# A change to a kernel

A Trainium2 kernel in raw Bass. Each change is traced through the code before it is run; then its result is given, and at the end why.

## The inputs

From the reference program:

~~~python
kernel_name = 'mk_xattn_ffn_d1_seqx_r4_555d32'
~~~

The reference program's inputs, by name, type and shape:

~~~text
x: float32 [4, 512, 512]
ctx_512: float32 [4, 512, 128]
L0_xattn_Wq: float32 [128, 128]
L0_xattn_Wk: float32 [128, 128]
L0_xattn_gamma_raw: float32 []
L0_ffn_gate_w: float32 [8, 512]
L0_ffn_w1: float32 [8, 352, 512]
L0_ffn_w2: float32 [8, 512, 352]
L0_ffn_w3: float32 [8, 352, 512]
L0_ffn_sw1: float32 [352, 512]
L0_ffn_sw2: float32 [512, 352]
L0_ffn_sw3: float32 [352, 512]
L0_ffn_expert_bias: float32 [8]
~~~

## The kernel

This version passes the check below. Parts that the changes do not touch are left out, as marked.

~~~python
from contextlib import ExitStack
import concourse.bass as bass
from concourse import mybir
ALU = mybir.AluOpType
ACT = mybir.ActivationFunctionType
AX = mybir.AxisListType
F32 = mybir.dt.float32
BF16 = mybir.dt.bfloat16
U32 = mybir.dt.uint32
I32 = mybir.dt.int32
P = 128
NB = 4
N = 512
D = 512
DC = 128
TOK = NB * N
TB = N // P
NT = NB * TB
DK = D // P
E = 8
HID = 352
HC = [(c, min(P, HID - c)) for c in range(0, HID, P)]
NH = len(HC)
TOPK_ATT = int(N * 0.3)
ROUNDS = (TOPK_ATT - 1) // 8
SIM_SCALE = 1.0 / (32.0 ** 0.5 * 4.0)
EPS = 1e-5
NEG = -3.0e38
GUESS = (0.35, 0.52, 0.70)
COUNTS = 3
AIM = float(TOPK_ATT - 4)
LEAST, MOST = float(TOPK_ATT - 8), float(TOPK_ATT - 1)
SLOTS = 2
REGION = TOK + P
U = 4
V = 8
OUT_BANK = (6, 4, 5, 0)
ID = 2
NR = -(-(TOK * SLOTS // P + E - 1) // V) * V
IDLE = NR - TOK * SLOTS // P
ROWS = E * REGION + IDLE * P
NPAD = E + IDLE
def xattn_moe_kernel(nc, x, ctxT, wqT, wkT, gamma, gate_wT, w1T, w3T, w2T, sw1T, sw3T, sw2T, bias, out):
    xs_dram = nc.dram_tensor("xs_sorted", (ROWS, D + ID), BF16, kind="Internal").ap()
    ro_dram = nc.dram_tensor("routed_out", (TOK * SLOTS + NPAD * P, D), BF16, kind="Internal").ap()
    with ExitStack() as ctx:
        def sb(name, shape, dt=F32):
            return ctx.enter_context(nc.sbuf_tensor(name, shape, dt))
        def sem(name):
            return ctx.enter_context(nc.semaphore(name))
        bank = [ctx.enter_context(nc.psum_tensor(f"bank{i}", [P, 512], F32)) for i in range(8)]
# ... lines 52 to 64 left out
        S = sb("S", [P, 2, TB, N])
        A = sb("A", [P, TB, N])
# ... lines 67 to 79 left out
        before = sb("before", [P, P], BF16)
# ... lines 81 to 151 left out
        def bf(v, shape_from, **kw):
            return v.bitcast(BF16).rearrange(shape_from, **kw)
# ... lines 154 to 174 left out
        sim_mm = sem("sim_mm")
        sim_sb = sem("sim_sb")
        sig_done = sem("sig_done")
        masked = sem("masked")
# ... lines 179 to 182 left out
        found_done = sem("found_done")
        flag_mm = sem("flag_mm")
# ... lines 185 to 201 left out
        rank_mm = sem("rank_mm")
        pos_done = sem("pos_done")
        xs_done = sem("xs_done")
        scat = [sem(f"scat{i}") for i in range(2 * SLOTS)]
# ... lines 206 to 233 left out
        dve_step = sem("dve_step")
# ... lines 235 to 265 left out
            def load(t, u):
                row = sp.value_load(rowtab[0:1, bass.ds(t, 1)], min_val=0, max_val=ROWS - P)
                sp.dma_start(xin[:, u, :], xs_dram[bass.ds(row, P), :]).then_inc(xin_in[u], 16)
# ... lines 269 to 280 left out
                    sp.wait_ge(so_mm, NT)
                if g == NT // 2:
                    sp.wait_ge(rg_mm, NR)
                sp.dma_start(back[g // (NT // 2)][:, g % (NT // 2):g % (NT // 2) + 2, :, :],
                             ro_v[:, g:g + 2, :, :]).then_inc(back_in[h], 16)
            for h in range(NT // 2):
                sp.wait_ge(comb, 2 * h + 2)
                sp.dma_start(out_v[:, 2 * h:2 * h + 2, :], xr[:, 2 * h:2 * h + 2, :]).then_inc(stored, 16)
            sp.wait_ge(stored, 16 * NT // 2)
        @block.gpsimd
        def _(pool):
            g_ = nc.gpsimd
            g_.memset(ident[:, :], 0.0).then_inc(const_base, 1)
            g_.memset(before[:, :], 1.0).then_inc(const_base, 1)
            g_.memset(tri8[:, :, :], 1.0).then_inc(const_base, 1)
            g_.memset(zrow[:, 0:D], 0.0).then_inc(zero_set, 1)
            g_.iota(zrow[:, D:D + ID * NPAD].bitcast(U32), [[P, NPAD]], base=TOK * SLOTS, channel_multiplier=1).then_inc(zero_set, 1)
            g_.iota(ids[:, :, :], [[SLOTS * P, NT], [1, SLOTS]], base=0, channel_multiplier=SLOTS).then_inc(zero_set, 1)
            g_.memset(onesb[:, :], 1.0).then_inc(consts, 1)
            g_.memset(mhalf[:, :], -0.5).then_inc(consts, 1)
            g_.memset(half[:, :], 0.5).then_inc(consts, 1)
            for u in range(V):
                g_.memset(place8[:, u:u + 1], float(E ** u)).then_inc(consts, 1)
            g_.memset(onef[:, :], 1.0).then_inc(consts, 1)
            g_.iota(iota8[:, :], [[1, E]], base=0, channel_multiplier=0,
                    allow_small_or_imprecise_dtypes=True).then_inc(consts, 1)
            g_.iota(iotap[:, :], [[0, 1]], base=0, channel_multiplier=1,
                    allow_small_or_imprecise_dtypes=True).then_inc(consts, 1)
            g_.iota(ebase[:, :], [[REGION, E]], base=0, channel_multiplier=0,
                    allow_small_or_imprecise_dtypes=True).then_inc(consts, 1)
            g_.iota(k128[:, :], [[P, TOK // P]], base=0, channel_multiplier=0,
                    allow_small_or_imprecise_dtypes=True).then_inc(consts, 1)
            g_.iota(tnum[:, :], [[1, NR]], base=0, channel_multiplier=0,
                    allow_small_or_imprecise_dtypes=True).then_inc(consts, 1)
            pool.wait_ge(const_base, 3)
            g_.affine_select(out=ident[:, :], in_=ident[:, :], compare_op=ALU.not_equal, fill=1.0,
                             base=0, pattern=[[-1, P]], channel_multiplier=1).then_inc(consts, 1)
            g_.affine_select(out=before[:, :], in_=before[:, :], compare_op=ALU.is_gt, fill=0.0,
                             base=0, pattern=[[1, P]], channel_multiplier=-1).then_inc(consts, 1)
            g_.affine_select(out=tri8[:, :, :], in_=tri8[:, :, :], compare_op=ALU.is_ge, fill=0.0,
                             base=0, pattern=[[1, E], [-1, E]], channel_multiplier=0).then_inc(consts, 1)
            def deviation(b):
                pool.wait_ge(var_s, b + 1)
                g_.tensor_tensor(sds[:, :], mvs[:, :, 1], half[:, :], ALU.pow).then_inc(std_s, 1)
            def inverse1(b):
                pool.wait_ge(var1, b + 1)
                g_.tensor_tensor(rs[:, b * TB:(b + 1) * TB], ve[:, b * TB:(b + 1) * TB], mhalf[:, :], ALU.pow).then_inc(rstd1, 1)
            def inverse2(b):
                pool.wait_ge(var2, b + 1)
                g_.tensor_tensor(rs2[:, :], ve2[:, :], mhalf[:, :], ALU.pow).then_inc(rstd2, 1)
            def weights(e):
                pool.dma_start(ew1[:, e, :], w1T[e]).then_inc(experts_in, 16)
                pool.dma_start(ew3[:, e, :], w3T[e]).then_inc(experts_in, 16)
                for c, (h0, hn) in enumerate(HC):
                    pool.dma_start(ew2[0:hn, e, c * D:(c + 1) * D], w2T[e, h0:h0 + hn, :]).then_inc(experts_in, 16)
            deviation(0)
            inverse1(0)
            inverse1(1)
            deviation(1)
            for b in range(NB):
                for e in range(b * E // NB, (b + 1) * E // NB):
                    weights(e)
                inverse2(b)
                if b == 0:
                    inverse1(2)
                    inverse1(3)
                pool.wait_ge(pos_done, b + 1)
                for i in range(TB):
                    g = b * TB + i
                    for k in range(SLOTS):
                        pool.wait_ge(xs_done, g * SLOTS + k + 1)
                        g_.tensor_copy(xs[:, g % 2, k, D:D + ID].bitcast(U32), ids[:, g, k:k + 1]).then_inc(id_set, 1)
                        pool.wait_ge(id_set, g * SLOTS + k + 1)
                        g_.indirect_dma_start(
                            xs_dram, bass.IndirectOffsetOnAxis(posu[:, g, k:k + 1], 0),
                            xs[:, g % 2, k, :], None).then_inc(scat[g % 2 * SLOTS + k], 16)
                if b + 2 < NB:
                    deviation(b + 2)
            pool.wait_ge(zero_set, 3)
            pool.wait_ge(pad_idx, 1)
            for e in range(E):
                g_.indirect_dma_start(xs_dram, bass.IndirectOffsetOnAxis(padu[:, e:e + 1], 0),
                                      zrow[:, ID * e:ID * e + D + ID], None).then_inc(pad_out, 16)
            for t in range(NR):
                pool.wait_ge(ro_sb, t + 1)
                g_.indirect_dma_start(ro_dram, bass.IndirectOffsetOnAxis(rid[:, t % V:t % V + 1], 0),
                                      osb[:, t % U, :], None).then_inc(ro_out[t % U], 16)
        @block.scalar
        def _(act):
            def qk_copy(b):
                for j, (dst, n) in enumerate(((qT, 0), (kT, 1))):
                    act.wait_ge(qk_mm, 2 * b + j + 1)
                    nc.scalar.copy(dst[:, :], bank[n][:, :]).then_inc(qk_sb, 1)
            def sim_copy(b):
                for i in range(TB):
                    g = b * TB + i
                    act.wait_ge(sim_mm, g + 1)
                    if b >= 2:
                        act.wait_ge(masked, (b - 1) * TB)
                    nc.scalar.copy(S[:, b % 2, i, :], bank[i % 2][:, :]).then_inc(sim_sb, 1)
            def sigmoids(b):
                if b >= 1:
                    act.wait_ge(at_mm, b * TB)
                    act.wait_ge(v_done, b * TB)
                for i in range(TB):
                    act.wait_ge(sim_sb, b * TB + i + 1)
                    nc.scalar.activation(A[:, i, :], S[:, b % 2, i, :], ACT.Sigmoid, scale=SIM_SCALE).then_inc(sig_done, 1)
            def norm1(b):
                act.wait_ge(coef1, b + 1)
                for i in range(TB):
                    v = xr[:, b * TB + i, :]
                    nc.scalar.activation(v, v, ACT.Identity, bias=cfb[:, b * TB + i:b * TB + i + 1],
                                         scale=cfa[:, b * TB + i:b * TB + i + 1]).then_inc(xln, 1)
            def count_guesses(b):
                act.wait_ge(guesses, b + 1)
                for j in range(3):
                    for i in range(TB):
                        if b * 3 * TB + j * TB + i >= 1:
                            act.wait_ge(signs, b * 3 * TB + j * TB + i)
                        nc.scalar.activation(junka[:, :], S[:, b % 2, i, :], ACT.Sign, bias=ntg[:, b % 2, j, i:i + 1],
                                             accum_out=sgn[:, b % 2, j, i:i + 1]).then_inc(signs, 1)
            def norm2(b):
                act.wait_ge(coef2, b + 1)
                if b >= 1:
                    act.wait_ge(xs_done, b * TB * SLOTS)
                    act.wait_ge(yt_mm, b * TB)
                for i in range(TB):
                    nc.scalar.activation(y[:, i, :], xr[:, b * TB + i, :], ACT.Identity,
                                         bias=nm2[:, i:i + 1], scale=rs2[:, i:i + 1]).then_inc(y_done, 1)
            def yt_copy(b):
                if b >= 2:
                    act.wait_ge(u_mm, NH * (b - 1))
                for i in range(TB):
                    act.wait_ge(yt_mm, b * TB + i + 1)
                    nc.scalar.copy(yT[:, b % 2, :, i * P:(i + 1) * P],
                                   bank[2 + i % 2][:, :].rearrange("p (c t) -> p c t", c=DK)).then_inc(yt_sb, 1)
            def scores(b):
                act.wait_ge(logit_mm, (b + 1) * TB)
                if b >= 1:
                    act.wait_ge(pos_done, b)
                nc.scalar.activation(sc[:, :, :], bank[7][:, 0:TB * E].rearrange("p (t e) -> p t e", e=E),
                                     ACT.Sigmoid).then_inc(score_done, 1)
            def scaled(b):
                act.wait_ge(gates, b + 1)
                for i in range(TB):
                    g = b * TB + i
                    for k in range(SLOTS):
                        if g >= 2:
                            act.wait_ge(scat[g % 2 * SLOTS + k], 16 * (g // 2))
                        nc.scalar.activation(xs[:, g % 2, k, 0:D], y[:, i, :], ACT.Copy,
                                             scale=gate[:, k, i:i + 1]).then_inc(xs_done, 1)
            def silu_shared(b, c):
                n, hn = b * NH + c, HC[c][1]
                act.wait_ge(g_mm, n + 1)
                if n >= 2:
                    act.wait_ge(hsh_done, n - 1)
                nc.scalar.activation(sil[0:hn, n % 2, :], bank[4][0:hn, :], ACT.Silu).then_inc(sil_done, 1)
            act.wait_ge(small_in, 48)
            nc.scalar.activation(gam[:, 1:2], gam[:, 0:1], ACT.Sigmoid).then_inc(gamma_sig, 1)
            qk_copy(0)
            sim_copy(0)
            count_guesses(0)
            sigmoids(0)
            norm1(0)
            qk_copy(1)
            sim_copy(1)
            norm1(1)
            count_guesses(1)
            for b in range(NB):
                if b >= 1:
                    silu_shared(b - 1, 0)
                norm2(b)
                yt_copy(b)
                scores(b)
                if b >= 1:
                    silu_shared(b - 1, 1)
                if b + 2 < NB:
                    qk_copy(b + 2)
                    sim_copy(b + 2)
                if b >= 1:
                    silu_shared(b - 1, 2)
                scaled(b)
                if b + 1 < NB:
                    sigmoids(b + 1)
                if b == 0:
                    norm1(2)
                    norm1(3)
                if b + 2 < NB:
                    count_guesses(b + 2)
            for c in range(NH):
                silu_shared(NB - 1, c)
            def silu_routed(t, u):
                act.wait_ge(rg_mm, t + 1)
                nc.scalar.activation(rsil[:, u % 2, :], bank[u % 2][:, 0:HID], ACT.Silu).then_inc(rs_done, 1)
            def out_routed(t, u):
                act.wait_ge(ro_mm, t + 1)
                nc.scalar.copy(osb[:, u % U, :], bank[6][:, :]).then_inc(ro_sb, 1)
            def step(it, u, first=False, second=False):
                t, v = it * U + u, (u - 1) % U
                if not first or u >= 2:
                    act.wait_ge(rh_done, t - 1)
                silu_routed(t, u)
                if first and u == 0:
                    return
                if u == 0 and not second:
                    act.wait_ge(ro_out[v], it * 16 - 16)
                elif u >= 1 and not first:
                    act.wait_ge(ro_out[v], it * 16)
                out_routed(t - 1, v)
            for u in range(U):
                step(0, u, first=True)
            for u in range(U):
                step(1, u, second=True)
            with act.Fori(2, NR // U) as it:
                for u in range(U):
                    step(it, u)
            act.wait_ge(ro_out[U - 1], 16 * (NR // U - 1))
            out_routed(NR - 1, U - 1)
        @block.tensor
        def _(pe):
            def project(b):
                if b == 0:
                    pe.wait_ge(qkw_in, 32)
                pe.wait_ge(ctx_in[b], 16)
                for j, w in enumerate((wq, wk)):
                    if b >= 1:
                        pe.wait_ge(sim_sb, (b - 1) * TB + 3 + j)
                    nc.tensor.matmul(bank[j][:, :], w[:, :], hT[:, b % 2, :], start=True, stop=True).then_inc(qk_mm, 1)
            def similarity(b):
                pe.wait_ge(qk_sb, 2 * b + 2)
                for i in range(TB):
                    if i >= 2:
                        pe.wait_ge(sim_sb, b * TB + i - 1)
                    nc.tensor.matmul(bank[i % 2][:, :], qT[:, i * P:(i + 1) * P], kT[:, :],
                                     start=True, stop=True).then_inc(sim_mm, 1)
            def turn_a(b):
                pe.wait_ge(masked, (b + 1) * TB)
                for i in range(TB):
                    if i >= 2:
                        pe.wait_ge(x2_done, b * TB + i - 1)
                    elif b >= 1:
                        pe.wait_ge(yt_sb, (b - 1) * TB + 3 + i)
                    for j in range(TB):
                        mm = nc.tensor.transpose(bank[2 + i % 2][:, j * P:(j + 1) * P],
                                                 A[:, j, i * P:(i + 1) * P], ident[:, :])
                    mm.then_inc(at_mm, 1)
            def turn_y(b, i):
                pe.wait_ge(y_done, b * TB + i + 1)
                if i < 2:
                    pe.wait_ge(x2_done, b * TB + 3 + i)
                else:
                    pe.wait_ge(yt_sb, b * TB + i - 1)
                for c in range(DK):
                    mm = nc.tensor.transpose(bank[2 + i % 2][:, c * P:(c + 1) * P],
                                             y[:, i, c * P:(c + 1) * P], ident[:, :])
                mm.then_inc(yt_mm, 1)
            def logits(b, i):
                if b >= 1 and i == 0:
                    pe.wait_ge(pos_done, b)
                pe.wait_ge(yt_sb, b * TB + i + 1)
                for c in range(DK):
                    mm = nc.tensor.matmul(bank[7][:, i * E:(i + 1) * E], yT[:, b % 2, c, i * P:(i + 1) * P],
                                          gw[:, c, :], start=(c == 0), stop=(c == DK - 1))
                mm.then_inc(logit_mm, 1)
            def ranks(b):
                pe.wait_ge(sel_done, b + 1)
                o = TB * E
                for i in range(TB):
                    for j in range(i + 1):
                        nc.tensor.matmul(bank[7][:, o + i * E:o + (i + 1) * E], (before if j == i else onesb)[:, :],
                                         Mb[:, j, :], start=(j == 0), stop=(j == i))
                for j in range(TB):
                    mm = nc.tensor.matmul(bank[7][:, 2 * o:2 * o + E], onesb[:, :], Mb[:, j, :],
                                          start=(j == 0), stop=(j == TB - 1))
                mm.then_inc(rank_mm, 1)
            def shared_g(b, c):
                h0, hn = HC[c]
                n = b * NH + c
                if n == 0:
                    pe.wait_ge(shared_in, 16 * (2 + NH))
                if n >= 1:
                    pe.wait_ge(sil_done, n)
                if c == 0 and b >= 1:
                    pe.wait_ge(so_add, b * TB)
                for k in range(DK):
                    mm = nc.tensor.matmul(bank[4][0:hn, :], sw1[:, k, h0:h0 + hn], yT[:, b % 2, k, :],
                                          start=(k == 0), stop=(k == DK - 1))
                mm.then_inc(g_mm, 1)
            def shared_u(b, c):
                h0, hn = HC[c]
                n = b * NH + c
                if n >= 1:
                    pe.wait_ge(hsh_done, n)
                for k in range(DK):
                    mm = nc.tensor.matmul(bank[5][0:hn, :], sw3[:, k, h0:h0 + hn], yT[:, b % 2, k, :],
                                          start=(k == 0), stop=(k == DK - 1))
                mm.then_inc(u_mm, 1)
            def shared_out(b):
                pe.wait_ge(hsh_done, (b + 1) * NH)
                for i in range(TB):
                    for c, (h0, hn) in enumerate(HC):
                        mm = nc.tensor.matmul(bank[OUT_BANK[i]][:, :], hsh[0:hn, c, i * P:(i + 1) * P],
                                              sw2[0:hn, c, :], start=(c == 0), stop=(c == NH - 1))
                    mm.then_inc(so_mm, 1)
            def flag_sum(b):
                pe.wait_ge(found_done, b + 1)
                nc.tensor.matmul(bank[7][0:1, 2 * TB * E + E:2 * TB * E + E + 1], found[:, :], onef[:, :],
                                 start=True, stop=True).then_inc(flag_mm, 1)
            project(0)
            pe.wait_ge(const_dve, 1)
            pe.wait_ge(consts, 12 + V)
            similarity(0)
            project(1)
            similarity(1)
            flag_sum(0)
            for b in range(NB):
                turn_a(b)
                if b >= 1:
                    shared_g(b - 1, 0)
                turn_y(b, 0)
                for i in range(1, TB):
                    turn_y(b, i)
                    logits(b, i - 1)
                logits(b, TB - 1)
                if b >= 1:
                    shared_u(b - 1, 0)
                    shared_g(b - 1, 1)
                ranks(b)
                if b + 2 < NB:
                    project(b + 2)
                    similarity(b + 2)
                if b >= 1:
                    shared_u(b - 1, 1)
                    shared_g(b - 1, 2)
                    shared_u(b - 1, 2)
                    shared_out(b - 1)
                if b + 1 < NB:
                    flag_sum(b + 1)
            for c in range(NH):
                shared_g(NB - 1, c)
                shared_u(NB - 1, c)
            shared_out(NB - 1)
            def turn_x(it, u):
                pe.wait_ge(xin_in[u % U], it * (16 * V // U) + 16 * (u // U + 1))
                for c in range(DK):
                    mm = nc.tensor.transpose(bank[2 + u % 2][:, :].bitcast(BF16)[:, c * P:(c + 1) * P],
                                             xin[:, u % U, c * P:(c + 1) * P], identb[:, :])
                mm.then_inc(rx_mm, 1)
            def up(e, w, dst, u):
                for k in range(DK):
                    mm = nc.tensor.matmul(dst[:, 0:HID], xT[:, u % 2, k, :], w[:, e, k * HID:(k + 1) * HID],
                                          start=(k == 0), stop=(k == DK - 1))
                return mm
            def turn_h(u):
                for c in range(NH):
                    mm = nc.tensor.transpose(bank[7][:, :].bitcast(BF16)[:, c * P:(c + 1) * P],
                                             rh[:, u % 2, c * P:(c + 1) * P], identb[:, :])
                mm.then_inc(rt_mm, 1)
            def down(e):
                for c, (h0, hn) in enumerate(HC):
                    mm = nc.tensor.matmul(bank[6][:, :], rhT[0:hn, c, :], ew2[0:hn, e, c * D:(c + 1) * D],
                                          start=(c == 0), stop=(c == NH - 1))
                mm.then_inc(ro_mm, 1)
            words_of = [pe.alloc_register(f"experts{j}") for j in range(NR // V)]
            def experts():
                w = pe.snap(words_of[0], min_val=0, max_val=E ** V - 1)
                return [(w >> 3 * u) & (E - 1) for u in range(V)]
            def step(it, u, e1, e, first=False, last=False):
                t = it * V + u
                if not last:
                    if not first or u >= 1:
                        pe.wait_ge(rx_sb, t)
                    turn_x(it, u + 1)
                pe.wait_ge(rx_sb, t + 1)
                if not first or u >= 2:
                    pe.wait_ge(rs_done, t - 1)
                up(e, ew1, bank[u % 2], u).then_inc(rg_mm, 1)
                if not first or u >= 1:
                    pe.wait_ge(rh_done, t)
                    if not first or u >= 2:
                        pe.wait_ge(rt_sb, t - 1)
                    turn_h(u - 1)
                up(e, ew3, bank[4 + u % 2], u).then_inc(ru_mm, 1)
                if not first or u >= 1:
                    pe.wait_ge(rt_sb, t)
                    if not first or u >= 2:
                        pe.wait_ge(ro_sb, t - 1)
                    down(e1)
            before_last = pe.alloc_register("last_expert")
            def turn(it, first=False, last=False):
                e1 = None if first else pe.snap(before_last, min_val=0, max_val=E - 1)
                for u, e in enumerate(experts()):
                    step(it, u, e1, e, first=first, last=last and u == V - 1)
                    e1 = e
                pe.reg_alu(before_last, words_of[0], 3 * (V - 1), ALU.logical_shift_right)
                for j in range(NR // V - 1):
                    pe.reg_mov(words_of[j], words_of[j + 1])
            pe.wait_ge(experts_in, 16 * E * (2 + NH))
# ... lines 679 to 683 left out
            turn_x(0, 0)
            turn(0, first=True)
            with pe.Fori(1, NR // V - 1) as it:
                turn(it)
            turn(NR // V - 1, last=True)
            t = NR
            pe.wait_ge(rh_done, t)
# ... lines 691 to 705 left out
        def _(dve):
            steps = [0]
            def mark(ins):
                steps[0] += 1
                return ins.then_inc(dve_step, 1)
            def settle():
                dve.wait_ge(dve_step, steps[0])
            v_ = nc.vector
            def stats1(b):
                dve.wait_ge(x_in[b], 16)
                o = slice(b * TB, (b + 1) * TB)
                for i in range(TB):
                    mark(v_.bn_stats(bn[:, i, :], xr[:, b * TB + i, :]))
                settle()
                for i in range(TB):
                    mark(v_.bn_aggr(mv[:, b * TB + i, :], bn[:, i, :]))
                settle()
                v_.tensor_scalar(ve[:, o], mv[:, o, 1], EPS, None, ALU.add).then_inc(var1, 1)
            def coefficients1(b):
                dve.wait_ge(rstd1, b + 1)
                o = slice(b * TB, (b + 1) * TB)
                mark(v_.tensor_scalar(cfa[:, o], rs[:, o], gam[:, 2:3], None, ALU.mult))
                settle()
                mark(v_.scalar_tensor_tensor(cfb[:, o], cfa[:, o], -1.0, mv[:, o, 0], ALU.mult, ALU.mult))
                settle()
                v_.tensor_scalar(cfa[:, o], cfa[:, o], 1.0, None, ALU.add).then_inc(coef1, 1)
            def search_start(b):
                for i in range(TB):
                    dve.wait_ge(sim_sb, b * TB + i + 1)
                    mark(v_.bn_stats(bns[:, i, :], S[:, b % 2, i, :]))
                settle()
                for i in range(TB - 1):
                    mark(v_.bn_aggr(mvs[:, i, :], bns[:, i, :]))
                v_.bn_aggr(mvs[:, TB - 1, :], bns[:, TB - 1, :]).then_inc(var_s, 1)
                settle()
            def first_guesses(b):
                dve.wait_ge(std_s, b + 1)
                for j, z in enumerate(GUESS):
                    mark(v_.scalar_tensor_tensor(pt2[:, b % 2, j, 0, :], sds[:, :], z, mvs[:, :, 0], ALU.mult, ALU.add))
                settle()
                v_.tensor_scalar(ntg[:, b % 2, :, :], pt2[:, b % 2, :, 0, :], -1.0, None, ALU.mult).then_inc(guesses, 1)
            def narrow(b):
                mid = pt2[:, b % 2, 1, 1:2, :].to_broadcast([P, 2, TB])
                mark(v_.tensor_scalar(over[:, :, :], mid, AIM, None, ALU.is_gt))
                mark(v_.tensor_scalar(under[:, :, :], mid, AIM, None, ALU.is_le))
                settle()
                mark(v_.copy_predicated(pt2[:, b % 2, 0, :, :], over[:, :, :], pt2[:, b % 2, 1, :, :]))
                mark(v_.copy_predicated(pt2[:, b % 2, 2, :, :], under[:, :, :], pt2[:, b % 2, 1, :, :]))
                settle()
# ... lines 755 to 767 left out
            def count(b):
                for i in range(TB):
                    mark(v_.tensor_scalar(junk[:, i, :], S[:, b % 2, i, :], pt2[:, b % 2, 1, 0, i:i + 1], None, ALU.is_ge,
                                          op1=ALU.add, accum_out=pt2[:, b % 2, 1, 1, i:i + 1]))
                settle()
            def search_first(b):
                dve.wait_ge(signs, 3 * TB * (b + 1))
                mark(v_.tensor_scalar(pt2[:, b % 2, :, 1, :], sgn[:, b % 2, :, :], 0.5, N / 2.0, ALU.mult, ALU.add))
                settle()
                narrow(b)
                secant(b)
            def search_step(b, last):
                count(b)
                narrow(b)
                if not last:
                    secant(b)
            def search_end(b):
                mark(v_.tensor_scalar(over[:, :, :], pt2[:, b % 2, 2, 1:2, :].to_broadcast([P, 2, TB]), LEAST, None, ALU.is_lt))
                settle()
                mark(v_.copy_predicated(pt2[:, b % 2, 2, :, :], over[:, :, :], pt2[:, b % 2, 0, :, :]))
                settle()
                mark(v_.tensor_scalar(need[:, :], pt2[:, b % 2, 2, 1, :], -1.0, MOST, ALU.mult, ALU.add))
                settle()
                mark(v_.tensor_tensor(pick[:, :, :], iota8[:, :].rearrange("p (t e) -> p t e", t=1).to_broadcast([P, TB, E]),
                                      need[:, :].rearrange("p (t e) -> p t e", e=1).to_broadcast([P, TB, E]), ALU.is_equal))
                settle()
                v_.tensor_reduce(found[:, :], pick[:, :, :].rearrange("p t e -> p (t e)"), AX.X, ALU.add).then_inc(found_done, 1)
            def windows(b, pair):
                for i in pair:
                    mark(v_.tensor_scalar(work[:, i % 2, :], S[:, b % 2, i, :], pt2[:, b % 2, 2, 0, i:i + 1], NEG, ALU.is_ge, ALU.mult))
                settle()
                for i in pair:
                    mark(v_.tensor_tensor(work[:, i % 2, :], work[:, i % 2, :], S[:, b % 2, i, :], ALU.add))
                settle()
                for i in pair:
                    mark(v_.max(m8[:, i, :], work[:, i % 2, :]))
                settle()
            def threshold(b):
                dve.wait_ge(found_done, b + 1)
                mark(v_.tensor_tensor(pick[:, :, :], pick[:, :, :], m8[:, :, :], ALU.mult))
                settle()
                mark(v_.tensor_reduce(thr[:, :], pick[:, :, :], AX.X, ALU.add))
                settle()
            def threshold_by_rounds(b):
                dve.wait_ge(flag_mm, b + 1)
                mark(v_.tensor_copy(flag[:, :], bank[7][0:1, 2 * TB * E + E:2 * TB * E + E + 1]))
                settle()
                done = dve.value_load(flag[0:1, 0:1], min_val=0, max_val=P * TB)
                w = work[:, 0, :]
                with dve.If(done < P * TB):
                    with dve.Fori(0, TB) as i:
                        dve.drain()
                        v_.tensor_copy(w, S[:, b % 2, :, :].rearrange("p t n -> p (t n)")[:, bass.ds(i * N, N)])
                        dve.drain()
                        with dve.Fori(0, ROUNDS) as _:
                            v_.max(s8[:, :], w)
                            dve.drain()
                            v_.match_replace(w, s8[:, :], w, NEG)
                            dve.drain()
                        v_.max(s8[:, :], w)
                        dve.drain()
                        q = (TOPK_ATT - 1) % 8
                        v_.tensor_copy(thr[:, bass.ds(i, 1)], s8[:, q:q + 1])
                        dve.drain()
                with dve.Else():
                    dve.nop()
            def mask(b):
                for i in range(TB):
                    dve.wait_ge(sig_done, b * TB + i + 1)
                    v_.scalar_tensor_tensor(A[:, i, :], S[:, b % 2, i, :], thr[:, i:i + 1], A[:, i, :],
                                            ALU.is_ge, ALU.mult).then_inc(masked, 1)
            def residual(b):
                for i in range(TB):
                    g = b * TB + i
                    dve.wait_ge(masked, g + 1)
                    dve.wait_ge(xln, g + 1)
                    v_.scalar_tensor_tensor(xr[:, g, :], A[:, i, :], gam[:, 3:4], xr[:, g, :],
                                            ALU.mult, ALU.add).then_inc(v_done, 1)
                for i in range(TB):
                    g = b * TB + i
                    dve.wait_ge(at_mm, g + 1)
                    dve.wait_ge(v_done, g + 1)
                    v_.scalar_tensor_tensor(xr[:, g, :], bank[2 + i % 2][:, :], gam[:, 3:4], xr[:, g, :],
                                            ALU.mult, ALU.add).then_inc(x2_done, 1)
                for i in range(TB):
                    dve.wait_ge(x2_done, b * TB + i + 1)
                    mark(v_.bn_stats(bn2[:, i, :], xr[:, b * TB + i, :]))
                settle()
                for i in range(TB):
                    mark(v_.bn_aggr(mv2[:, i, :], bn2[:, i, :]))
                settle()
                v_.tensor_scalar(ve2[:, :], mv2[:, :, 1], EPS, None, ALU.add).then_inc(var2, 1)
            def coefficients2(b):
                dve.wait_ge(rstd2, b + 1)
                v_.scalar_tensor_tensor(nm2[:, :], rs2[:, :], -1.0, mv2[:, :, 0], ALU.mult, ALU.mult).then_inc(coef2, 1)
            def route(b):
                dve.wait_ge(score_done, b + 1)
                bc = biasb[:, :].rearrange("p (t e) -> p t e", t=1).to_broadcast([P, TB, E])
                mark(v_.tensor_tensor(scb[:, :, :], sc[:, :, :], bc, ALU.add))
                settle()
                for i in range(TB):
                    mark(v_.max(top[:, i, :], scb[:, i, :]))
                settle()
                for i in range(TB):
                    mark(v_.max_index(topi[:, i, :], top[:, i, :], scb[:, i, :]))
                settle()
                mark(v_.tensor_copy(topf[:, :, :], topi[:, :, 0:SLOTS]))
                settle()
                io = iota8[:, :].rearrange("p (t e) -> p t e", t=1).to_broadcast([P, TB, E])
                for k in range(SLOTS):
                    mark(v_.tensor_tensor(oh[:, k, :, :], io, topf[:, :, k:k + 1].to_broadcast([P, TB, E]), ALU.is_equal))
                settle()
                if b >= 1:
                    dve.wait_ge(xs_done, b * TB * SLOTS)
                v_.tensor_tensor(Mb[:, :, :], oh[:, 0, :, :], oh[:, 1, :, :], ALU.add).then_inc(sel_done, 1)
                for k in range(SLOTS):
                    mark(v_.tensor_tensor(tmp8[:, k, :, :], oh[:, k, :, :], sc[:, :, :], ALU.mult))
                settle()
                v_.tensor_reduce(gate[:, :, :].rearrange("p k t -> p (k t)"),
                                 tmp8[:, :, :, :].rearrange("p k t e -> p (k t) e"), AX.X, ALU.add).then_inc(gates, 1)
            def place(b):
                dve.wait_ge(rank_mm, b + 1)
                dve.wait_ge(gates, b + 1)
                o = TB * E
                cb = carry[:, :].rearrange("p (t e) -> p t e", t=1).to_broadcast([P, TB, E])
                mark(v_.tensor_tensor(pos[:, :, :], bank[7][:, o:2 * o].rearrange("p (t e) -> p t e", e=E), cb, ALU.add))
                settle()
                for k in range(SLOTS):
                    mark(v_.tensor_tensor(tmp8[:, k, :, :], oh[:, k, :, :], pos[:, :, :], ALU.mult))
                mark(v_.tensor_tensor(carry[:, :], carry[:, :], bank[7][:, 2 * o:2 * o + E], ALU.add))
                settle()
                mark(v_.tensor_reduce(posf[:, :, :], tmp8[:, :, :, :], AX.X, ALU.add))
                settle()
                v_.tensor_copy(posu[:, b * TB:(b + 1) * TB, :].rearrange("p t k -> p k t"), posf[:, :, :]).then_inc(pos_done, 1)
            def mult_shared(b, c):
                n, hn = b * NH + c, HC[c][1]
                dve.wait_ge(sil_done, n + 1)
                dve.wait_ge(u_mm, n + 1)
                if b >= 1:
                    dve.wait_ge(so_mm, b * TB)
                v_.tensor_tensor(hsh[0:hn, c, :], sil[0:hn, n % 2, :], bank[5][0:hn, :], ALU.mult).then_inc(hsh_done, 1)
            def add_shared(b, tiles=range(TB)):
                for i in tiles:
                    g = b * TB + i
                    dve.wait_ge(so_mm, g + 1)
                    v_.tensor_tensor(xr[:, g, :], xr[:, g, :], bank[OUT_BANK[i]][:, :], ALU.add).then_inc(so_add, 1)
            def make_tables():
                mark(v_.tensor_scalar(padf[:, :], carry[:, :], iotap[:, 0:1], None, ALU.add))
                mark(v_.tensor_tensor(cnt[:, :], carry[:, :], ebase[:, :], ALU.subtract))
                settle()
                v_.tensor_copy(padu[:, :], padf[:, :]).then_inc(pad_idx, 1)
                KT = TOK // P
                mark(v_.tensor_tensor(gt[:, :, :], cnt[:, :].rearrange("p (e k) -> p e k", k=1).to_broadcast([P, E, KT]),
                                      k128[:, :].rearrange("p (e k) -> p e k", e=1).to_broadcast([P, E, KT]), ALU.is_gt))
                settle()
                mark(v_.tensor_reduce(ntl[:, :], gt[:, :, :], AX.X, ALU.add))
                settle()
                mark(v_.tensor_tensor(cumm[:, :, :], tri8[:, :, :],
                                      ntl[:, :].rearrange("p (e f) -> p e f", e=1).to_broadcast([P, E, E]), ALU.mult))
                settle()
                mark(v_.tensor_reduce(cum[:, :], cumm[:, :, :], AX.X, ALU.add))
                settle()
                mark(v_.tensor_tensor(cmp[:, :, :], tnum[:, :].rearrange("p (t e) -> p t e", e=1).to_broadcast([1, NR, E]),
                                      cum[0:1, :].rearrange("p (t e) -> p t e", t=1).to_broadcast([1, NR, E]), ALU.is_ge))
                settle()
                mark(v_.tensor_tensor(cmn[:, :, :], cmp[:, :, :],
                                      ntl[0:1, :].rearrange("p (t e) -> p t e", t=1).to_broadcast([1, NR, E]), ALU.mult))
                mark(v_.tensor_reduce(et[:, :], cmp[:, :, :], AX.X, ALU.add))
                settle()
                mark(v_.tensor_reduce(cprev[:, :], cmn[:, :, :], AX.X, ALU.add))
                mark(v_.tensor_scalar(ete[:, :], et[:, :], float(E - 1), None, ALU.min))
                settle()
                mark(v_.tensor_tensor(cprev[:, :], tnum[:, :], cprev[:, :], ALU.subtract))
                mark(v_.tensor_scalar(et[:, :], et[:, :], float(REGION), None, ALU.mult))
                mark(v_.tensor_tensor(ete[:, :].rearrange("p (j u) -> p j u", u=V), ete[:, :].rearrange("p (j u) -> p j u", u=V),
                                      place8[:, :].rearrange("p (j u) -> p j u", j=1).to_broadcast([1, NR // V, V]), ALU.mult))
                settle()
                mark(v_.scalar_tensor_tensor(rowf[:, :], cprev[:, :], float(P), et[:, :], ALU.mult, ALU.add))
                mark(v_.tensor_reduce(word[:, :], ete[:, :].rearrange("p (j u) -> p j u", u=V), AX.X, ALU.add))
                settle()
                mark(v_.tensor_copy(words[:, :], word[:, :]))
                settle()
                v_.tensor_copy(rowtab[:, :], rowf[:, :]).then_inc(tables, 1)
            dve.wait_ge(gamma_sig, 1)
            mark(v_.tensor_scalar(gam[:, 2:3], gam[:, 1:2], -1.0, 1.0, ALU.mult, ALU.add))
            mark(v_.tensor_scalar(gam[:, 3:4], gam[:, 1:2], 0.5, None, ALU.mult))
            dve.wait_ge(consts, 12 + V)
            mark(v_.tensor_copy(carry[:, :], ebase[:, :]))
            v_.tensor_copy(identb[:, :], ident[:, :]).then_inc(const_dve, 1)
            settle()
            search_start(0)
            first_guesses(0)
            for b in (0, 1):
                stats1(b)
                coefficients1(b)
            search_first(0)
            search_step(0, False)
            search_start(1)
            search_step(0, False)
            first_guesses(1)
            search_step(0, True)
            search_end(0)
            for b in range(NB):
                windows(b, (0, 1))
                if b >= 2:
                    add_shared(b - 2, (0, 1))
                windows(b, (2, 3))
                if 1 <= b < NB - 1:
                    first_guesses(b + 1)
                if b >= 2:
                    add_shared(b - 2, (2, 3))
                threshold(b)
                threshold_by_rounds(b)
                mask(b)
                residual(b)
                coefficients2(b)
                if b == 0:
                    for c in range(2, NB):
                        stats1(c)
                        coefficients1(c)
                if b + 1 < NB:
                    search_first(b + 1)
                    search_step(b + 1, False)
                route(b)
                if b >= 1:
                    mult_shared(b - 1, 0)
                if b + 1 < NB:
                    search_step(b + 1, False)
                place(b)
                if b >= 1:
                    mult_shared(b - 1, 1)
                if b + 1 < NB:
                    search_step(b + 1, True)
                    search_end(b + 1)
                if b >= 1:
                    mult_shared(b - 1, 2)
                if b + 2 < NB:
                    search_start(b + 2)
            add_shared(NB - 2)
            make_tables()
            for c in range(NH):
                mult_shared(NB - 1, c)
            add_shared(NB - 1)
            def out_x(t, u, it=0):
                dve.wait_ge(rx_mm, t + 1)
                v_.tensor_copy(rid[:, u % V:u % V + 1], xin[:, u % U, D:D + ID].bitcast(U32))
                v_.tensor_copy(xT[:, u % 2, :, :].rearrange("p c t -> p (c t)"),
                               bank[2 + u % 2][:, :].bitcast(BF16)[:, 0:DK * P]).then_inc(rx_sb, 1)
            def out_h(t):
                dve.wait_ge(rt_mm, t + 1)
                v_.tensor_copy(rhT[:, :, :].rearrange("p c t -> p (c t)"),
                               bank[7][:, :].bitcast(BF16)[:, 0:NH * P]).then_inc(rt_sb, 1)
            def mult(t, u):
                dve.wait_ge(rs_done, t + 1)
                dve.wait_ge(ru_mm, t + 1)
                v_.tensor_tensor(rh[:, u % 2, 0:HID], rsil[:, u % 2, :], bank[4 + u % 2][:, 0:HID], ALU.mult).then_inc(rh_done, 1)
            def step(it, u, first=False, last=False):
                t = it * V + u
                if not last:
                    if not first or u >= 1:
                        dve.wait_ge(ru_mm, t)
                    if not first:
                        dve.wait_ge(ro_out[(u + 1) % U], it * (16 * V // U) + 16 * ((u + 1) // U - 1))
                    elif u + 1 == V:
                        dve.wait_ge(ro_out[0], 16)
                    out_x(t + 1, u + 1)
                if not first or u >= 1:
                    if not first or u >= 2:
                        dve.wait_ge(ro_mm, t - 1)
                    out_h(t - 1)
                if not first or u >= 2:
                    dve.wait_ge(rt_mm, t - 1)
                mult(t, u)
            dve.wait_ge(so_add, NT)
            v_.memset(A[:, 2, 0:NH * P], 0.0).then_inc(const_dve, 1)
            dve.wait_ge(const_dve, 2)
            out_x(0, 0)
            for u in range(V):
                step(0, u, first=True)
            with dve.Fori(1, NR // V - 1) as it:
                for u in range(V):
                    step(it, u)
            for u in range(V):
                step(NR // V - 1, u, last=(u == V - 1))
            dve.wait_ge(ro_mm, NR - 1)
            out_h(NR - 1)
            for g in range(NT):
                dve.wait_ge(sum_mm, g + 1)
                v_.tensor_tensor(xr[:, g, :], xr[:, g, :], bank[g % 4][:, :], ALU.add).then_inc(comb, 1)
def kernel(x, ctx_512, L0_xattn_Wq, L0_xattn_Wk, L0_xattn_gamma_raw, L0_ffn_gate_w, L0_ffn_w1, L0_ffn_w2, L0_ffn_w3,
           L0_ffn_sw1, L0_ffn_sw2, L0_ffn_sw3, L0_ffn_expert_bias):
    import numpy as np
    import concourse.bacc as bacc
    from concourse.bass_utils import run_bass_kernel_spmd
    def up(w):
        return np.ascontiguousarray(np.asarray(w).T.reshape(DK, P, -1).transpose(1, 0, 2))
    arrays = {
        "x": np.ascontiguousarray(np.asarray(x).reshape(TOK, D)),
# ... lines 1066 to 1077 left out
    }
    nc = bacc.Bacc("TRN2", target_bir_lowering=False, num_devices=1)
    args = [nc.dram_tensor(name, a.shape, mybir.dt.from_np(a.dtype), kind="ExternalInput").ap()
            for name, a in arrays.items()]
    out = nc.dram_tensor("out", (TOK, D), F32, kind="ExternalOutput").ap()
# ... lines 1083 to 1086 left out
~~~

## The check

Each version is built for the chip and then run in the instruction-level simulator with its race detector on. The run must end, and the outputs must be finite and agree with the reference within bounds. A version can fail by a data race, a semaphore race, a deadlock, NaN or inf, wrong values, a read of memory that it has not written, or a refusal by the build. The simulator fills memory that was never written with NaN and refuses most reads of bytes that still belong to an earlier tile.

## Change 1, to the kernel above

~~~diff
--- before.py
+++ after.py
@@ -338,14 +338,16 @@
             inverse1(1)
             deviation(1)
             for b in range(NB):
-                for e in range(b * E // NB, (b + 1) * E // NB):
-                    weights(e)
                 inverse2(b)
                 if b == 0:
                     inverse1(2)
                     inverse1(3)
+                for e in range(b * E // NB, (b + 1) * E // NB):
+                    weights(e)
                 pool.wait_ge(pos_done, b + 1)
                 for i in range(TB):
+                    if i == 2 and b + 2 < NB:
+                        deviation(b + 2)
                     g = b * TB + i
                     for k in range(SLOTS):
                         pool.wait_ge(xs_done, g * SLOTS + k + 1)
@@ -354,8 +356,6 @@
                         g_.indirect_dma_start(
                             xs_dram, bass.IndirectOffsetOnAxis(posu[:, g, k:k + 1], 0),
                             xs[:, g % 2, k, :], None).then_inc(scat[g % 2 * SLOTS + k], 16)
-                if b + 2 < NB:
-                    deviation(b + 2)
             pool.wait_ge(zero_set, 3)
             pool.wait_ge(pad_idx, 1)
             for e in range(E):
@@ -447,12 +447,13 @@
             norm1(1)
             count_guesses(1)
             for b in range(NB):
-                if b >= 1:
-                    silu_shared(b - 1, 0)
                 norm2(b)
                 yt_copy(b)
                 scores(b)
-                if b >= 1:
+                if b + 1 < NB:
+                    sigmoids(b + 1)
+                if b >= 1:
+                    silu_shared(b - 1, 0)
                     silu_shared(b - 1, 1)
                 if b + 2 < NB:
                     qk_copy(b + 2)
@@ -460,8 +461,6 @@
                 if b >= 1:
                     silu_shared(b - 1, 2)
                 scaled(b)
-                if b + 1 < NB:
-                    sigmoids(b + 1)
                 if b == 0:
                     norm1(2)
                     norm1(3)
@@ -575,9 +574,11 @@
                     mm = nc.tensor.matmul(bank[5][0:hn, :], sw3[:, k, h0:h0 + hn], yT[:, b % 2, k, :],
                                           start=(k == 0), stop=(k == DK - 1))
                 mm.then_inc(u_mm, 1)
-            def shared_out(b):
+            def shared_out(b, tiles=range(TB)):
                 pe.wait_ge(hsh_done, (b + 1) * NH)
-                for i in range(TB):
+                for i in tiles:
+                    if OUT_BANK[i] == 0:
+                        pe.wait_ge(sim_sb, min(b + 4, NB) * TB)
                     for c, (h0, hn) in enumerate(HC):
                         mm = nc.tensor.matmul(bank[OUT_BANK[i]][:, :], hsh[0:hn, c, i * P:(i + 1) * P],
                                               sw2[0:hn, c, :], start=(c == 0), stop=(c == NH - 1))
@@ -595,27 +596,30 @@
             flag_sum(0)
             for b in range(NB):
                 turn_a(b)
-                if b >= 1:
-                    shared_g(b - 1, 0)
+                if b >= 2:
+                    shared_out(b - 2, (0, 1, 2))
                 turn_y(b, 0)
                 for i in range(1, TB):
                     turn_y(b, i)
                     logits(b, i - 1)
                 logits(b, TB - 1)
-                if b >= 1:
+                if b >= 2:
+                    shared_out(b - 2, (3,))
+                if b >= 1:
+                    shared_g(b - 1, 0)
                     shared_u(b - 1, 0)
                     shared_g(b - 1, 1)
                 ranks(b)
                 if b + 2 < NB:
                     project(b + 2)
                     similarity(b + 2)
+                if b + 1 < NB:
+                    flag_sum(b + 1)
                 if b >= 1:
                     shared_u(b - 1, 1)
                     shared_g(b - 1, 2)
                     shared_u(b - 1, 2)
-                    shared_out(b - 1)
-                if b + 1 < NB:
-                    flag_sum(b + 1)
+            shared_out(NB - 2)
             for c in range(NH):
                 shared_g(NB - 1, c)
                 shared_u(NB - 1, c)
@@ -967,42 +971,46 @@
             first_guesses(1)
             search_step(0, True)
             search_end(0)
+            windows(0, (0, 1))
+            windows(0, (2, 3))
             for b in range(NB):
-                windows(b, (0, 1))
-                if b >= 2:
-                    add_shared(b - 2, (0, 1))
-                windows(b, (2, 3))
-                if 1 <= b < NB - 1:
-                    first_guesses(b + 1)
-                if b >= 2:
-                    add_shared(b - 2, (2, 3))
                 threshold(b)
                 threshold_by_rounds(b)
                 mask(b)
                 residual(b)
                 coefficients2(b)
+                if b + 1 < NB:
+                    search_first(b + 1)
+                    search_step(b + 1, False)
                 if b == 0:
                     for c in range(2, NB):
                         stats1(c)
                         coefficients1(c)
+                if b >= 2:
+                    add_shared(b - 2, (0, 1, 2))
                 if b + 1 < NB:
-                    search_first(b + 1)
                     search_step(b + 1, False)
                 route(b)
+                if b >= 2:
+                    add_shared(b - 2, (3,))
                 if b >= 1:
                     mult_shared(b - 1, 0)
-                if b + 1 < NB:
-                    search_step(b + 1, False)
-                place(b)
-                if b >= 1:
-                    mult_shared(b - 1, 1)
                 if b + 1 < NB:
                     search_step(b + 1, True)
                     search_end(b + 1)
+                place(b)
+                if b + 1 < NB:
+                    windows(b + 1, (0, 1))
+                if b >= 1:
+                    mult_shared(b - 1, 1)
+                if b + 1 < NB:
+                    windows(b + 1, (2, 3))
+                if b + 2 < NB:
+                    search_start(b + 2)
                 if b >= 1:
                     mult_shared(b - 1, 2)
                 if b + 2 < NB:
-                    search_start(b + 2)
+                    first_guesses(b + 2)
             add_shared(NB - 2)
             make_tables()
             for c in range(NH):
~~~

### Trace

1. The diff, hunk by hunk.
 - Pool: `weights(e)` moves after `inverse2`/`inverse1`; `deviation(b + 2)` moves from after the scatters to `i == 2`. Touches sds, mvs, var_s, std_s, scat, experts_in.
 - ACT: `silu_shared(b - 1, 0)` moves after `scores(b)`; `sigmoids(b + 1)` moves ahead of `scaled(b)`. Touches A, S, sil, bank 4.
 - PE `shared_out`: gains `tiles` and a `sim_sb` wait for bank 0.
 - PE loop: `shared_out(b - 2, ...)` is deferred one block and split; `shared_g(b - 1, 0)` comes after the logits; `flag_sum(b + 1)` comes before `shared_u(b - 1, 1)`; `shared_out(NB - 2)` follows the loop. Touches banks 0, 4, 5, 6, 7.
 - DVE: windows of block b+1 run in iteration b; `search_end(b + 1)` moves before `place(b)`; `add_shared` is split 3+1; `first_guesses(b + 2)` ends the iteration. Touches work, m8, pick, found, pt2, bank 7.

2. Pool order: can `deviation` at `i == 2` close a cycle? For b=0 it waits `var_s` 3, from `search_start(2)`, which waits `sim_sb` 12 from `sim_copy(2)`. That copy waits `masked` 4, from `mask(0)`, already past. The pool first scatters g=0 and g=1, needing `xs_done` 4. In `scaled(0)`, g=2 waits `scat[0] >= 16`, given by the g=0 scatter ahead of the deviation. For b=1 the chain is `scaled(1)` after `silu_shared(0, 2)`, after PE `shared_g(0, 2)`, after `flag_sum(2)`, after `search_end(2)` in DVE iteration 1; no link returns to `first_guesses(3)`. sds is overwritten only after `var_s` b+3, raised after `first_guesses(b + 1)` settled. No cycle.

3. `inverse1(2)` and `inverse1(3)` wait `var1` 3 and 4. DVE reaches `stats1(2)` after `search_first(1)` and one step, which need `signs` 24 from the ACT preamble's `count_guesses(1)`. Closed. The weight loads depend on nothing moved.

4. ACT `sigmoids(b + 1)`: does it overwrite A too early? It waits `at_mm` and `v_done` at (b+1)*4, so `turn_a(b)` and the first loop of `residual(b)` are done with A. Both precede `coef2(b)`, so neither wait blocks. `sim_copy(b + 2)` overwrites S[b % 2] after `masked` (b+1)*4; all DVE reads of that half for block b precede `mask(b)`. Closed.

5. Deferred `shared_out`, counted. At b=2: `shared_out(0, (0, 1, 2))` waits `hsh_done` 3, met in DVE iteration 1, and writes banks 6, 4, 5. Tile 3 waits `sim_sb` min(4,4)*4=16; `similarity(3)` and `sim_copy(3)` belong to iteration 1, so 16 arrives. `add_shared(0, (0, 1, 2))` and then tile 3 raise `so_add` to 4. PE's `shared_g(1, 0)` waits `so_add` 4 before bank 4 is reused, and it also guards banks 5, 6, 0 for later PE work. `mult_shared(1, 0)` waits `so_mm` 4, met by tile 3 before `shared_g(1, 0)`.
 At b=3 the values are `hsh_done` 6, `so_mm` 8, `so_add` 8. After the loop `shared_out(2)` waits `hsh_done` 9, `add_shared(2)` gives `so_add` 12, and `shared_g(3, 0)` waits 12. The counts agree.

6. DVE to PE cycle through the earlier `flag_sum(b + 1)`? It waits `found_done` b+2. Before `search_end(b + 1)`, DVE needs `score_done`, tile 3's `so_mm`, and `mult_shared(b - 1, 0)`. The last needs `shared_g`/`shared_u(b - 1, 0)`, on PE before `ranks(b)`, and ACT's silu after `sigmoids(b + 1)`. None stands behind `flag_sum(b + 1)`. The later `mult_shared(b - 1, 1)` needs `shared_u(b - 1, 1)`, behind the flag, but the flag is then already satisfied. No deadlock.

7. windows of block b+1 in iteration b: pt2 is settled in `search_end(b + 1)`; work was last used by `threshold_by_rounds(b)`, and each pair ends in `settle()`. m8 and pick are consumed by `threshold(b + 1)` after `found_done`. In `secant` and the left-out buffer declarations nothing is decided here; possible aliases are not visible.

8. Bank 7. Question: is `flag_sum(b + 1)` still ordered against the DVE reads of bank 7? The write is
 `nc.tensor.matmul(bank[7][0:1, 2 * TB * E + E:...], found[:, :], onef[:, :], start=True, ...)`, that is column 72 on partition 0. `place(b)` reads `bank[7][:, o:2 * o]` (columns 32 to 63) and `bank[7][:, 2 * o:2 * o + E]` (64 to 71) on all 128 partitions.
 The bytes are disjoint, but bank and quadrant 0 are shared.

9. The order before the change: `place(b)` ran its bank reads and settled them, and only later did `search_end(b + 1)` raise `found_done`. The wait `pe.wait_ge(found_done, b + 1)` in `flag_sum` therefore also ordered the write after those reads.
 After the change, DVE runs `search_end(b + 1)`, raising `found_done`, and then `place(b)`. Does another wait take over? On PE between `ranks(b)` and the flag matmul for b=0 stand `project(2)` (`sim_sb` 7, 8) and `similarity(2)` (`qk_sb` 6, `sim_sb` 9 and 10). ACT supplies these with `qk_copy(2)` and `sim_copy(2)`, which need `masked` 4. Nothing there is raised by `place(0)`. For b=2 no projection stands between at all. `pos_done` is waited for in `logits(b + 1, 0)`, after the flag. In the other direction, `place(b)` waits `rank_mm` and `gates`, not `flag_mm`; that wait comes in `threshold_by_rounds(b + 1)`.

10. Is this only theoretical? At b=0 PE can sit parked on `found_done` 2 while DVE runs the steps for block 1. The last reduce of `search_end(1)` releases PE and is followed on DVE directly by `place(0)`, whose first instruction reads bank 7. The carry addition reads it again shortly after.
 The Trainium skill's PSUM page states that a TensorE write and a VectorE read of one bank and 32-partition quadrant raise PSUM_COLLISION, even on disjoint columns, and that colliding reads mostly return wrong data. Disjoint columns thus give no protection. The existing `pos_done` wait in `logits`, whose columns 0 to 31 are also disjoint from what `place` reads, is a guard of the same bank relation.

11. Other bank 7 pairs: `scores(b)` reads before `sel_done`, so `ranks(b)` follows it; `logits(b + 1)` keeps `pos_done`; the flag copy follows `flag_mm`. `start=True` on the flag finds no open group, since `ranks(b)` has completed in PE order.

12. Weighing: semaphore counts, slots and the deferred output banks hold, and no deadlock appears. The one fault is the unordered TensorE write of bank 7 by `flag_sum(b + 1)` beside the VectorE reads in `place(b)`, missing an order on every schedule from b=0. The forecast is a PSUM bank conflict reported as a data race. The residual doubt is whether the detector compares banks or only bytes.

Verdict before the run: it fails with a data race (chance of passing: 10 in 100).

### Result

The version failed with a data race.

~~~text
PsumBankConflict: PSUM bank conflict (core 0): PE WRITE(bank7) and the earlier DVE READ(bank7) both use PSUM bank 7, partitions 0-31, and nothing orders them: the earlier instruction is DVE instruction #243 and engine PE is only synchronized with DVE instructions through #239.
Prior Instruction I-4272 : DVE TensorTensor out=[dt.float32@carry_set:[[8, 128], [1, 8]]] in=[dt.float32@carry_set:[[8, 128], [1, 8]], dt.float32@bank7_set+64:[[512, 128], [1, 8]]] op=AluOpType.add  update:S[dve_step]++1
Current Instruction I-1344 :  PE Matmult wait:S[found_done]>=2 out=[dt.float32@bank7_set+72:[[512, 1], [1, 1]]] in=[dt.float32@onef_set:[[1, 128], [1, 1]], dt.float32@found_set:[[1, 128], [1, 1]]] start_tensor_calc=True stop_tensor_calc=True tile_size=(128, 32) tile_position=(0, 0)  update:S[flag_mm]++1
~~~

## Trying a fix

Step 9 found it: I-1344 is `flag_sum(1)`, waiting only `found_done` 2; I-4272, DVE #243, is `place(0)`'s carry addition, beyond PE's #239. Missing is a wait for `pos_done` b in `flag_sum(b)`, b >= 1; that keeps the new `search_end`-first order.

~~~diff
--- before.py
+++ after.py
@@ -586,4 +586,6 @@
             def flag_sum(b):
                 pe.wait_ge(found_done, b + 1)
+                if b >= 1:
+                    pe.wait_ge(pos_done, b)
                 nc.tensor.matmul(bank[7][0:1, 2 * TB * E + E:2 * TB * E + E + 1], found[:, :], onef[:, :],
                                  start=True, stop=True).then_inc(flag_mm, 1)
~~~

`place(b - 1)` raises `pos_done` to b only after a `settle()` that covers both bank 7 reads, so the flag write follows them for blocks 1 to 3. The new risk is a cycle: `place` needs `rank_mm` and `gates`, both supplied before the flag, while `mult_shared(b - 2, 1)` comes after `place(b - 1)`. No cycle appears. A hidden fault in left-out buffers remains possible; the deferred output counts look closed. Chance of passing: 86 in 100.

The patched version passed the check.

The passing run confirms that the conflict is gone and that no deadlock follows; the patched version was not run on a chip. The patch cures the fault and keeps the change's order. It gives up the flag matmul's overlap with the rest of `place`, since `pos_done` rises only on the copy to `posu`. Placing `place(b)` before `search_end(b + 1)` would also restore the order, at the cost of that part of the change.

## Why change 1 failed

The deciding rule, from the message and the Trainium skill's PSUM page, is that accesses of two engines to one bank and 32-partition quadrant must be ordered, even at disjoint columns. Before change 1, `place(b)` came ahead of `search_end(b + 1)`, so `found_done` ordered the reads as a side effect.

A run on a chip could go wrong: the skill page says an overlap raises `PSUM_COLLISION` and colliding reads mostly return wrong data. Change 1 was not run on a chip.

The trace in hindsight. The forecast was right. Steps 8 to 10 decided it.

Step 9 has one false statement: "ACT supplies these with `qk_copy(2)` and `sim_copy(2)`". `sim_sb` 7 and 8 come from `sim_copy(1)`, which has no wait for `masked`; `qk_copy(2)` gives `qk_sb` 6, and `sim_copy(2)` gives `sim_sb` 9 and 10. The conclusion stands, since none of these depends on `place(0)`. Step 3 is also false where it says that the weight loads depend on nothing moved: in block 0 Pool now reaches them only after `inverse1(3)`, whose `var1` 4 comes from the moved `stats1(3)`. No cycle follows, since the printed wait for `experts_in` comes on PE only after the block loop. Step 4 is loose where it says that all DVE reads of that half precede `mask(b)`: `mask(b)` itself reads `S[:, b % 2, i, :]` last, but `masked` rises on those instructions, so the order it claims holds.

The message settles step 12's doubt: the checker compares banks and partitions, not bytes alone. The patched version's run ended, which agrees with the deadlock checks of steps 2 and 6. Step 7 left aliases in unprinted declarations open; the passing run showed no fault from them.

To carry over. When a reorder moves a semaphore's increment ahead of PSUM accesses, check whether the wait on that semaphore also ordered another engine's access to the same bank and 32-partition quadrant, even at disjoint columns.
